# A change to a kernel

A Trainium2 kernel in raw Bass. Each change is traced through the code before it is run; then its result is given, and at the end why.

## The inputs

The reference program's inputs, by name, type and shape:

~~~text
x: float32 [8, 100, 512]
ctx_2048: float32 [8, 361, 512]
L0_attn_proj_in_w: float32 [512, 512]
L0_attn_proj_in_b: float32 [512]
L0_attn_proj_out_w: float32 [512, 512]
L0_attn_proj_out_b: float32 [512]
L0_attn_A: float32 [512, 16]
L0_attn_B_w: float32 [16, 512]
L0_attn_C_w: float32 [512, 16]
L0_attn_D_param: float32 [512]
L0_xattn_ln_w: float32 [512]
L0_xattn_ln_b: float32 [512]
L0_xattn_wq: float32 [2048, 512]
L0_xattn_wq_scale: float32 []
L0_xattn_q_in_scale: float32 [512]
L0_xattn_wqx: float32 [2048, 512]
L0_xattn_wqx_scale: float32 []
L0_xattn_qx_in_scale: float32 [512]
L0_xattn_wk: float32 [1024, 512]
L0_xattn_wk_scale: float32 []
L0_xattn_k_in_scale: float32 [512]
L0_xattn_wv: float32 [1024, 512]
L0_xattn_wv_scale: float32 []
L0_xattn_v_in_scale: float32 [512]
L0_xattn_w_kv_x: float32 [2048, 512]
L0_xattn_qln_w: float32 [128]
L0_xattn_qln_b: float32 [128]
L0_xattn_kln_w: float32 [128]
L0_xattn_kln_b: float32 [128]
L0_xattn_qxln_w: float32 [128]
L0_xattn_qxln_b: float32 [128]
L0_xattn_kxln_w: float32 [128]
L0_xattn_kxln_b: float32 [128]
L0_xattn_wproj: float32 [512, 4096]
L0_xattn_proj_w_scale: float32 []
L0_xattn_proj_in_scale: float32 []
L0_xattn_proj_smooth: float32 [4096]
L0_ffn_w1: float32 [2048, 512]
L0_ffn_b1: float32 [2048]
L0_ffn_w2: float32 [512, 2048]
L0_ffn_b2: float32 [512]
L1_attn_wq: float32 [512, 3072]
L1_attn_wkv_a: float32 [512, 192]
L1_attn_wkv_b: float32 [128, 4096]
L1_attn_wo: float32 [2048, 512]
L1_xattn_q_w: float32 [512, 512]
L1_xattn_q_b: float32 [512]
L1_xattn_k_w: float32 [512, 512]
L1_xattn_k_b: float32 [512]
L1_xattn_v_w: float32 [512, 512]
L1_xattn_v_b: float32 [512]
L1_xattn_k_img_w: float32 [512, 512]
L1_xattn_k_img_b: float32 [512]
L1_xattn_v_img_w: float32 [512, 512]
L1_xattn_v_img_b: float32 [512]
L1_xattn_o_w: float32 [512, 512]
L1_xattn_o_b: float32 [512]
L1_xattn_norm_q_w: float32 [512]
L1_xattn_norm_k_w: float32 [512]
L1_xattn_norm_k_img_w: float32 [512]
L1_ffn_w_gate_up: float32 [4096, 512]
L1_ffn_w_proj: float32 [512, 2048]
~~~

## The kernel

This version passes the check below. Parts that the changes do not touch are left out, as marked.

~~~python
import numpy as np
import concourse.bass as bass
from concourse import mybir
from contextlib import ExitStack
F32 = mybir.dt.float32
BF16 = mybir.dt.bfloat16
I16 = mybir.dt.int16
ACT = mybir.ActivationFunctionType
ALU = mybir.AluOpType
AX_X = mybir.AxisListType.X
P = 128
B, T, D = 8, 100, 512
N = B * T
C = D // P
HALF = N // 2
TC = 361
S = 16
# ... lines 18 to 41 left out
def layer_norm(nc, core, tag, src, dst, eps, affine=None, fetch=None):
# ... lines 43 to 48 left out
        mean_ready, cen_ready, sq_ready, var_ready, std_ready, inv_ready, scaled = (core.sem(f"{tag}_{n}") for n in (
            "mean_ready", "cen_ready", "sq_ready", "var_ready", "std_ready", "inv_ready", "scaled"))
# ... lines 51 to 54 left out
        def spread(t):
            return t.unsqueeze(1).broadcast_to([P, C, QUARTER])
# ... lines 57 to 119 left out
        def sb(name, shape, dt=F32):
            return ctx.enter_context(nc.sbuf_tensor(f"mix_{name}", shape, dt))
# ... lines 122 to 288 left out
TILES = [(0, P), (P, P), (2 * P, TC - 2 * P)]
# ... lines 290 to 292 left out
        def sb(name, shape, dt=F32):
            return ctx.enter_context(nc.sbuf_tensor(f"qi_{name}", shape, dt))
# ... lines 295 to 297 left out
        S_ = {n: core.sem(f"qi_{n}") for n in ("recip_done", "scaled", "clip_done", "exponent", "magic", "summed", "rounded")}
# ... lines 299 to 325 left out
                dve.tensor_tensor(total[:, r], y[:, r], m[:, r], ALU.add).then_inc(S_["summed"], 1)
# ... lines 327 to 331 left out
def quantised_attention_stage(nc, core, a):
    X, psum, ctxT = core.X, core.psum, core.ctx
    with ExitStack() as outer:
        xq = outer.enter_context(nc.sbuf_tensor("qa_xq", [P, 4, C, N], BF16))
        w_raw = outer.enter_context(nc.sbuf_tensor("qa_w_raw", [P, C, GW], F32))
        with ExitStack() as ctx:
            lno = ctx.enter_context(nc.sbuf_tensor("qa_lno", [P, C, N], F32))
# ... lines 339 to 350 left out
def grouped_attention(nc, core, a, xq, w_raw, ctx_in, w0_in):
    X, psum, ctxT = core.X, core.psum, core.ctx
    R2 = TILES[2][1]
    with ExitStack() as ctx:
        def sb(name, shape, dt=F32):
            return ctx.enter_context(nc.sbuf_tensor(f"qa_{name}", shape, dt))
        kv_raw = sb("kv_raw", [P, 2, C, 256])
        o_raw, smooth = sb("o_raw", [P, 4, D]), sb("smooth", [P, 4])
        w3 = sb("w3", [P, 2, 3, C, GW], BF16)
        o3 = sb("o3", [P, 2, 3, 4, D], BF16)
        qT, kT, kxT = sb("qT", [P, 4, T]), sb("kT", [P, T]), sb("kxT", [P, TC])
# ... lines 362 to 366 left out
        mx, nm, sums, rsum = sb("mx", [T, 4]), sb("nm", [T, 4]), sb("sums", [T, 4]), sb("rsum", [T, 4])
        prob = sb("prob", [T, 2, TC + T])
        pT = sb("pT", [P, 8, T])
# ... lines 370 to 372 left out
        S_ = {n: core.sem(f"qa_{n}") for n in (
            "w_in", "kv_in", "o_in", "sm_in", "scales",
            "w_scaled", "w_hi", "w_rest", "w_mid", "w_lo", "o_hi", "o_rest", "o_mid", "o_lo", "rsm_ready",
            "ctx_mm", "tok_mm", "tok_st", "tok_mv", "ctx_st", "stats_ready", "sd_ready", "recip_done",
            "rs_ready", "tok_rs", "ctx_nrm", "tok_nrm", "tt_mm", "tt_out", "tx_mm", "tx_out",
            "s_mm", "max_done", "nm_ready", "exp_done", "rsum_ready", "prob_ready", "pt_mm",
# ... lines 379 to 456 left out
            def scores(n):
                pe.wait_ge(S_["tt_out"], n + 1)
                pe.wait_ge(S_["tx_out"], n + 1)
                if not early(n, 1):
                    pe.wait_ge(S_["o_read"], n)
                for h in range(2):
                    pe.matmul(psum[0:T, 6 + h, 0:TC], qT[:, 2 + h, :], kxT[:, :], start=True, stop=True)
                    mm = pe.matmul(psum[0:T, 6 + h, TC:TC + T], qT[:, h, :], kT[:, :], start=True, stop=True)
                mm.then_inc(S_["s_mm"], 1)
            def turn_probs(n):
                pe.wait_ge(S_["prob_ready"], n + 1)
                for i, (t0, rows) in enumerate(TILES):
                    for h in range(2):
                        at = (2 * i + h) % 4
                        pe.transpose(psum[0:rows, 6 + i // 2, at * T:(at + 1) * T],
                                     prob[:, h, t0:t0 + rows], ident[0:T, 0:T])
                for h in range(2):
                    mm = pe.transpose(psum[0:T, 7, (2 + h) * T:(3 + h) * T], prob[:, h, TC:TC + T],
                                      ident[0:T, 0:T])
                mm.then_inc(S_["pt_mm"], 1)
# ... lines 477 to 518 left out
        def _(act):
# ... lines 520 to 530 left out
            def exps(n):
                act.wait_ge(S_["nm_ready"], n + 1)
                for h in range(2):
                    act.activation(prob[:, h, 0:TC], psum[0:T, 6 + h, 0:TC], ACT.Exp, scale=QK_SCALE,
                                   bias=nm[:, h:h + 1], accum_out=sums[:, h:h + 1])
                    last = act.activation(prob[:, h, TC:TC + T], psum[0:T, 6 + h, TC:TC + T], ACT.Exp,
                                          scale=QK_SCALE, bias=nm[:, 2 + h:3 + h], accum_out=sums[:, 2 + h:3 + h])
                last.then_inc(S_["exp_done"], 1)
                act.activation(spare[:, :], core.eps[1.0], ACT.Sqrt)
            def probs_out(n):
                act.wait_ge(S_["pt_mm"], n + 1)
                act.activation(pT[:, 0:4, :], psum[:, 6, 0:4 * T].rearrange("p (i t) -> p i t", t=T),
                               ACT.Copy).then_inc(S_["pt_out_act"], 1)
            def step(g, s, b, n):
# ... lines 545 to 554 left out
                for i, (_, rows) in enumerate(TILES):
                    last = act.activation(nrm_x[0:rows, i, :], psum[0:rows, i // 2, (i % 2) * 256:(i % 2) * 256 + P],
# ... lines 557 to 563 left out
        def _(dve):
            def split_w(g, slot, k):
# ... lines 566 to 571 left out
                at = 0
                for kind, width in zip(KINDS, KIND_COLS):
                    last = dve.tensor_scalar(w_raw[:, k, at:at + width], w_raw[:, k, at:at + width],
# ... lines 575 to 598 left out
            def token_stats(b, n):
# ... lines 600 to 604 left out
                for i in range(5):
                    last = dve.bn_aggr(mv[0:T, 3 + i, :], st[0:T, 3 + i, :])
                last.then_inc(S_["tok_mv"], 1)
            def context_stats(n):
# ... lines 609 to 615 left out
                for i, (_, rows) in enumerate(TILES):
                    last = dve.bn_aggr(mv[0:rows, i, :], st[0:rows, i, :])
                last.then_inc(S_["stats_ready"], 1)
            def normalise_heads(n):
# ... lines 620 to 626 left out
                for i, (bank, c0) in enumerate(token_at):
                    last = dve.tensor_scalar(nrm_t[:, i, :], psum[0:T, bank, c0:c0 + P], mv[0:T, 3 + i, 0:1],
                                             sd[0:T, 3 + i:4 + i], ALU.subtract, ALU.mult)
                last.then_inc(S_["tok_nrm"], 1)
            def maxima(n):
                dve.wait_ge(S_["s_mm"], n + 1)
                dve.reduce_max(mx[:, 0:2], psum[0:T, 6:8, 0:TC], AX_X)
                dve.reduce_max(mx[:, 2:4], psum[0:T, 6:8, TC:TC + T], AX_X).then_inc(S_["max_done"], 1)
                dve.wait_ge(S_["max_done"], n + 1)
                dve.tensor_scalar(nm[:, :], mx[:, :], -QK_SCALE, None, ALU.mult).then_inc(S_["nm_ready"], 1)
            def normalise_probs(n):
# ... lines 638 to 640 left out
                for h in range(2):
                    dve.tensor_scalar(prob[:, h, 0:TC], prob[:, h, 0:TC], rsum[:, h:h + 1], None, ALU.mult)
                    last = dve.tensor_scalar(prob[:, h, TC:TC + T], prob[:, h, TC:TC + T], rsum[:, 2 + h:3 + h],
                                             None, ALU.mult)
                last.then_inc(S_["prob_ready"], 1)
            def probs_out(n):
                dve.wait_ge(S_["pt_mm"], n + 1)
                dve.tensor_copy(pT[0:R2, 4:6, :], psum[0:R2, 7, 0:2 * T].rearrange("p (i t) -> p i t", t=T))
                dve.tensor_copy(pT[0:T, 6:8, :], psum[0:T, 7, 2 * T:4 * T].rearrange("p (i t) -> p i t", t=T)).then_inc(
                    S_["pt_out_dve"], 1)
# ... lines 651 to 702 left out
            last = G * B - 1
# ... lines 704 to 770 left out
def split_and_measure(nc, core, parts, raws, raw_in, half):
    with ExitStack() as ctx:
        def sb(name, shape, dt=F32):
            return ctx.enter_context(nc.sbuf_tensor(f"tf_{name}", shape, dt))
        rest, mag = sb("rest", [P, C, N]), sb("mag", [P, 2, F], BF16)
        sums = [sb(f"sums{i}", [P, raw.shape[1]]) for i, raw in enumerate(raws)]
        total, scale = sb("total", [P, 2]), sb("scale", [P, 2])
        S_ = {n: core.sem(f"tf_{n}") for n in (
            "hi", "left", "mid", "mag_ready", "totalled", "all_sum", "scale_ready")}
        block = ctx.enter_context(nc.Block())
        @block.scalar
        def _(act):
# ... lines 783 to 785 left out
            for i, raw in enumerate(raws):
                for k in range(raw.shape[1]):
# ... lines 788 to 791 left out
                    act.activation(mag[:, n % 2, 0:raw.shape[2]], raw[:, k, :], ACT.Abs,
                                   accum_out=sums[i][:, k:k + 1]).then_inc(S_["mag_ready"], 1)
# ... lines 794 to 823 left out
def ternary_feed_forward(nc, core, parts, raws, half):
    X, psum = core.X, core.psum
    LEAD = 3
    with ExitStack() as ctx:
        def sb(name, shape, dt=F32):
            return ctx.enter_context(nc.sbuf_tensor(f"tff_{name}", shape, dt))
# ... lines 830 to 834 left out
        S_ = {n: core.sem(f"tff_{n}") for n in (
            "low_ready", "w_ready", "zeroed", "h_mm", "hid_ready", "hi_ready", "rest_ready", "mid_ready", "h3_ready",
            "y_all", "y_out")}
# ... lines 838 to 845 left out
        def cols(j):
            return slice(j * P, (j + 1) * P) if isinstance(j, int) else bass.ds(j * P, P)
        def at(t, j):
# ... lines 849 to 889 left out
        def _(act):
            for half_at in range(2):
                def chunk(j, m, r, ahead):
                    act.wait_ge(S_["h_mm"], m + 1)
                    bias = core.param("b1", j) if isinstance(j, int) else core.params[:, bass.ds(j + PARAM_AT["b1"], 1)]
# ... lines 895 to 938 left out
FLT_EPS = float(np.finfo(np.float32).eps)
def gated_feed_forward(nc, core, parts, w, w_in):
    X, psum = core.X, core.psum
    with ExitStack() as ctx:
        def sb(name, shape, dt=F32):
            return ctx.enter_context(nc.sbuf_tensor(f"gf_{name}", shape, dt))
# ... lines 945 to 950 left out
        scaled = sb("scaled", [P, 2, HALF])
        S_ = {n: core.sem(f"gf_{n}") for n in (
            "zeroed", "h_mm", "gate_ready", "hid_ready", "hi_ready", "rest_ready", "mid_ready", "h3_ready",
            "y_all", "y_out", "sq_ready", "ssq_ready", "ssq_mm", "rms_ready", "inv_ready", "scaled_ready")}
        block = ctx.enter_context(nc.Block())
        @block.tensor
        def _(pe):
            def of(j, u, k):
                return w[:, bass.ds(j, 1), u, k * P:(k + 1) * P].rearrange("p j o -> p (j o)")
# ... lines 960 to 1001 left out
        def _(act):
            for half in range(2):
# ... lines 1004 to 1012 left out
                act.activation(rms[:, half, :], psum[:, 4, 0:HALF], ACT.Sqrt, scale=1.0 / F,
                               bias=core.eps[FLT_EPS]).then_inc(S_["rms_ready"], 1)
# ... lines 1015 to 1070 left out
NOPE, ROPE, LORA, HEADS = 128, 64, 128, 16
QUADS = HEADS // 4
LQ_COLS = 4 * NOPE + 4 * ROPE
LA_SCALE = float(1.0 / np.sqrt(NOPE + ROPE))
def latent_attention_stage(nc, core, a, Y, made, scratch):
# ... lines 1076 to 1081 left out
    X, psum = core.X, core.psum
# ... lines 1083 to 1095 left out
    with ExitStack() as ctx:
        def sb(name, shape, dt=F32):
            return ctx.enter_context(nc.sbuf_tensor(f"la_{name}", shape, dt))
# ... lines 1099 to 1104 left out
        qT, q_rot, kT = sb("qT", [P, 4, N]), sb("q_rot", [P, 2, N]), sb("kT", [P, 4, N])
        v, oT = sb("v", [T, B, 4 * P]), sb("oT", [P, 4, N])
        by_cos, by_sin = sb("by_cos", [P, 2, HALF]), sb("by_sin", [P, 2, HALF])
        mx, nm, sums, rsum = (sb(x, [T, 2, 4]) for x in ("mx", "nm", "sums", "rsum"))
        prob, pT = sb("prob", [T, 2, 4, T]), sb("pT", [T, 2, 4, T])
# ... lines 1110 to 1114 left out
        S_ = {n: core.sem(f"la_{n}") for n in (
            "wa_in", "tables_in", "wq_in", "wkv_in", "wo_in", "lat_mm", "lat_out", "krot_ready", "masks",
            "unit_mm", "act", "dve", "swap_ready", "s_mm", "max_done", "nm_ready", "exp_done", "rsum_ready",
            "prob_ready", "pt_mm", "pt_out", "o_mm", "o_out", "proj_mm", "proj_out", "copied",
            "gw_ready", "mag_ready", "sign_ready", "sum_mm", "scale_ready", "big_ready", "big_scale", "what_ready",
            "diff_ready", "made_ready", "stored")}
        block = ctx.enter_context(nc.Block())
        def cols(h):
# ... lines 1123 to 1150 left out
        def _(pe):
            ident = core.ident
            def scores(g, b):
                tok = slice(b * T, (b + 1) * T)
                for h in range(4):
                    out = psum[0:T, b % 2, h * T:(h + 1) * T]
                    pe.matmul(out, qT[:, h, tok], kT[:, h, tok], start=True, stop=False)
                    pe.matmul(out, q_rot[:, h // 2, tok], k_rot[:, h % 2, tok], start=False, stop=False)
                    mm = pe.matmul(out, ident_b[:, :], mask_b[:, :], start=False, stop=True)
                mm.then_inc(S_["s_mm"], 1)
# ... lines 1161 to 1182 left out
            with pe.Fori(0, QUADS) as g:
                pe.wait_ge(S_["wq_in"], 16 * g + 16)
                pe.wait_ge(S_["wkv_in"], 16 * g + 16)
                for q, (kind, i, h) in enumerate(units):
# ... lines 1187 to 1190 left out
                    if kind in ("q", "rot"):
                        at = i * NOPE if kind == "q" else 4 * NOPE + i * P
# ... lines 1193 to 1241 left out
        def _(act):
            def exps(g, b):
                n, r = g * B + b, b % 2
                act.wait_ge(S_["nm_ready"], n + 1)
                for h in range(4):
                    last = act.activation(prob[:, r, h, :], psum[0:T, r, h * T:(h + 1) * T], ACT.Exp, scale=LA_SCALE,
                                          bias=nm[:, r, h:h + 1], accum_out=sums[:, r, h:h + 1])
                last.then_inc(S_["exp_done"], 1)
# ... lines 1250 to 1262 left out
            act.activation(ident_b[:, :], core.ident[0:T, 0:T], ACT.Copy).then_inc(S_["masks"], 1)
            act.activation(spare[:, 0:1], core.eps[1.0], ACT.Copy).then_inc(S_["unit_mm"], 1)
            act.activation(spare[:, 1:2], core.eps[1.0], ACT.Copy).then_inc(S_["proj_mm"], 1)
            act.activation(spare[:, 3:4], core.eps[1.0], ACT.Copy).then_inc(S_["gw_ready"], 2)
            act.activation(Y[:, :, :], X[:, :, :], ACT.Copy).then_inc(S_["copied"], 1)
            with act.Fori(0, QUADS) as g:
                for q, (kind, i, h) in enumerate(units):
                    if takes_out[kind] == "act":
                        act.wait_ge(S_["unit_mm"], g * len(units) + q + 2)
                        act.activation((qT if kind == "q" else kT)[:, i, cols(h)], psum[:, q % RING, 0:HALF],
                                       ACT.Copy).then_inc(S_["act"], 1)
# ... lines 1274 to 1276 left out
                for b in range(B):
                    if b + 1 < B:
                        exps(g, b + 1)
                    act.wait_ge(S_["pt_mm"], g * B + b + 1)
                    act.activation(pT[:, b % 2], psum[0:T, 2 + b % 2, 0:4 * T].rearrange("p (h t) -> p h t", t=T),
                                   ACT.Copy).then_inc(S_["pt_out"], 1)
                magnitude_and_sign(g, 3)
        @block.vector
        def _(dve):
            def maxima(g, b):
                n, r = g * B + b, b % 2
                dve.wait_ge(S_["s_mm"], n + 1)
                dve.reduce_max(mx[:, r, :], psum[0:T, r, 0:4 * T].rearrange("p (h t) -> p h t", t=T), AX_X).then_inc(S_["max_done"], 1)
                dve.wait_ge(S_["max_done"], n + 1)
                dve.tensor_scalar(nm[:, r, :], mx[:, r, :], -LA_SCALE, None, ALU.mult).then_inc(S_["nm_ready"], 1)
# ... lines 1292 to 1317 left out
            def result_out(g, b):
                dve.wait_ge(S_["o_mm"], g * B + b + 1)
                dve.tensor_copy(oT[:, :, b * T:(b + 1) * T],
                                psum[:, 4 + b % 2, 0:4 * T].rearrange("p (h t) -> p h t", t=T)).then_inc(S_["o_out"], 1)
# ... lines 1322 to 1329 left out
            for h in range(2):
                for j in range(2):
                    rows = slice(j * ROPE, (j + 1) * ROPE)
                    dve.tensor_tensor(k_rot[rows, j, cols(h)], by_cos[rows, h, :], by_sin[rows, h, :],
                                      ALU.add).then_inc(S_["krot_ready"], 1)
# ... lines 1335 to 1337 left out
            for r0 in range(0, P, ROPE // 2):
                c0 = r0 ^ (ROPE // 2)
                dve.tensor_scalar(neg_swap[r0:r0 + ROPE // 2, c0:c0 + ROPE // 2],
                                  core.ident[r0:r0 + ROPE // 2, r0:r0 + ROPE // 2], -1.0, None, ALU.mult).then_inc(
                    S_["swap_ready"], 1)
            dve.memset(mx[:, 0, 0:1], 0.0).then_inc(S_["o_out"], 2)
            dve.memset(mx[:, 0, 1:2], 0.0).then_inc(S_["proj_out"], 2)
# ... lines 1345 to 1347 left out
            with dve.Fori(0, QUADS) as g:
                for q, (kind, i, h) in enumerate(units):
# ... lines 1350 to 1359 left out
                    elif kind == "swap":
                        dve.wait_ge(S_["dve"], unit_out(g, ("rot", i, h)))
                        dve.tensor_tensor(q_rot[:, i, cols(h)], by_cos[:, i, :], psum[:, q % RING, 0:HALF],
                                          ALU.add).then_inc(S_["dve"], 1)
# ... lines 1364 to 1371 left out
                for b in range(B):
# ... lines 1373 to 1375 left out
                    dve.wait_ge(S_["exp_done"], n + 1)
                    dve.reciprocal(rsum[:, r, :], sums[:, r, :]).then_inc(S_["rsum_ready"], 1)
# ... lines 1378 to 1383 left out
                for i in range(2 * C):
                    c, h = i // 2, i % 2
                    dve.wait_ge(S_["proj_mm"], g * 2 * C + i + 2)
                    dve.tensor_tensor(Y[:, c, cols(h)], Y[:, c, cols(h)], psum[:, 6 + i % 2, 0:HALF],
                                      ALU.add).then_inc(S_["proj_out"], 1)
# ... lines 1389 to 1394 left out
        def _(pool):
            def through(g, x):
# ... lines 1397 to 1401 left out
                pool.tensor_tensor(made[:, x], gw[:, r], diff[:, :, :], ALU.add).then_inc(S_["made_ready"], 1)
# ... lines 1403 to 1407 left out
            with pool.Fori(0, QUADS - 1) as g:
                quad(g)
                pool.wait_ge(S_["made_ready"], g * 4 + 6)
                pool.dma_start(scratch[bass.ds(g, 1)].rearrange("g j p x -> p (g j) x"),
# ... lines 1412 to 1415 left out
TXT = TC - IMG
HD = 32
IT_SCALE = float(1.0 / np.sqrt(np.float32(HD)))
def image_text_stage(nc, core, a):
    X = core.X
    with ExitStack() as outer:
        qn = outer.enter_context(nc.sbuf_tensor("it_qn", [P, C, N], F32))
        kT = outer.enter_context(nc.sbuf_tensor("it_kT", [P, C, B, TC], F32))
        v = outer.enter_context(nc.sbuf_tensor("it_v", [P, B, 3, D], F32))
        row = outer.enter_context(nc.sbuf_tensor("it_row", [B, D], F32))
        with nc.sbuf_tensor("it_context", [P, C, B * TC], F32) as ctxT:
            image_text_projections(nc, core, a, qn, kT, v, row, ctxT)
            core.release()
        oT = outer.enter_context(nc.sbuf_tensor("it_oT", [P, C, N], F32))
        image_text_attention(nc, core, a, qn, kT, v, row, oT)
        core.release()
def image_text_projections(nc, core, a, qn, kT, v, row, ctxT):
    X, psum = core.X, core.psum
    with ExitStack() as ctx:
        def sb(name, shape, dt=F32):
            return ctx.enter_context(nc.sbuf_tensor(f"itp_{name}", shape, dt))
        w = [sb(f"w{i}", [P, C, D]) for i in range(3)]
        sq, rms = sb("sq", [P, C, HALF]), sb("rms", [P, 2, HALF])
        S_ = {n: core.sem(f"itp_{n}") for n in ("w_q", "w_ki", "w_kt", "w_vi", "w_vt", "kq_mm", "kq_out", "sq_ready", "sq_summed",
                                                "ssq_mm", "rms_ready", "inv_ready", "normed", "v_mm", "v_out")}
# ... lines 1441 to 1444 left out
        def root(act, n):
# ... lines 1446 to 1448 left out
            act.activation(rms[:, n % 2, 0:width(groups[n])], psum[:, 4 + n % 2, 0:width(groups[n])], ACT.Sqrt,
                           scale=1.0 / D, bias=core.eps[1e-6]).then_inc(S_["rms_ready"], 1)
        def width(g):
            return HALF if g[0] == "q" else TC
        def dest(g, c):
            return qn[:, c, g[1] * HALF:(g[1] + 1) * HALF] if g[0] == "q" else kT[:, c, g[1], :]
        def dest_all(g):
            return qn[:, :, g[1] * HALF:(g[1] + 1) * HALF] if g[0] == "q" else kT[:, :, g[1], :]
        def segments(g):
            if g[0] == "q":
                return [(0, HALF, 0, "q_b", "nq_w")]
            return [(0, IMG, 1, "k_img_b", "nki_w"), (IMG, TC, 2, "k_b", "nk_w")]
        @block.sync
        def _(sp):
# ... lines 1463 to 1465 left out
            for b in range(B):
                sp.dma_start(ctxT[:, :, b * TC:(b + 1) * TC], a["context"][b]).then_inc(c_in[b], 16)
# ... lines 1468 to 1472 left out
        def _(pe):
# ... lines 1474 to 1480 left out
            for n, g in enumerate(groups):
# ... lines 1482 to 1486 left out
                for c in range(C):
# ... lines 1488 to 1490 left out
                    for x0, x1, wi, _, _ in segments(g):
                        for k in range(C):
                            src = X[:, k, g[1] * HALF:(g[1] + 1) * HALF] if g[0] == "q" \
                                else ctxT[:, k, g[1] * TC + x0:g[1] * TC + x1]
                            mm = pe.matmul(psum[:, q % 4, x0:x1], w[wi][:, k, c * P:(c + 1) * P], src,
# ... lines 1496 to 1501 left out
            for n, (b, i) in enumerate(v_units):
                if n == 3:
                    square_sum(len(groups) - 1)
                t0, rows = TILES[i]
                if n >= 2:
                    pe.wait_ge(S_["v_out"], n - 1)
                for k in range(C):
                    mm = pe.matmul(psum[0:rows, 6 + n % 2, :], ctxT[:, k, b * TC + t0:b * TC + t0 + rows],
# ... lines 1510 to 1512 left out
            for k in range(C):
                mm = pe.matmul(psum[0:B, 6, :], ctxT[:, k, IMG - 1::TC], w[0][:, k, :],
# ... lines 1515 to 1517 left out
        def _(act):
            for n, g in enumerate(groups):
                for c in range(C):
                    act.wait_ge(S_["kq_mm"], n * C + c + 1)
                    for x0, x1, _, bias, _ in segments(g):
                        last = act.activation(dest(g, c)[:, x0:x1], psum[:, (n * C + c) % 4, x0:x1], ACT.Identity,
                                              bias=core.param(bias, c))
                    last.then_inc(S_["kq_out"], 1)
# ... lines 1526 to 1530 left out
                    root(act, n - 1)
            for n, (b, i) in enumerate(v_units):
                if n == 3:
                    root(act, len(groups) - 1)
                rows = TILES[i][1]
                act.wait_ge(S_["v_mm"], n + 1)
                act.activation(v[0:rows, b, i, :], psum[0:rows, 6 + n % 2, :], ACT.Copy).then_inc(S_["v_out"], 1)
            act.wait_ge(S_["v_mm"], len(v_units) + 1)
            act.activation(row[:, :], psum[0:B, 6, :], ACT.Copy).then_inc(S_["v_out"], 1)
        @block.vector
        def _(dve):
            for n, g in enumerate(groups):
                dve.wait_ge(S_["sq_ready"], n + 1)
                for i, terms in enumerate((2, 1)):
                    into, other = sq[:, 0:terms, 0:width(g)], sq[:, terms:2 * terms, 0:width(g)]
                    if n + i:
                        dve.wait_ge(S_["sq_summed"], 2 * n + i)
                    dve.tensor_tensor(into, into, other, ALU.add).then_inc(S_["sq_summed"], 1)
                dve.wait_ge(S_["rms_ready"], n + 1)
                r = rms[:, n % 2, 0:width(g)]
                dve.reciprocal(r, r).then_inc(S_["inv_ready"], 1)
                dve.wait_ge(S_["inv_ready"], n + 1)
                for c in range(C):
                    for x0, x1, _, _, nw in segments(g):
                        last = dve.scalar_tensor_tensor(dest(g, c)[:, x0:x1], dest(g, c)[:, x0:x1], core.param(nw, c),
                                                        r[:, x0:x1], ALU.mult, ALU.mult)
                last.then_inc(S_["normed"], 1)
            dve.wait_ge(S_["v_out"], len(v_units))
            dve.memset(v[0:1, :, 2, :], 0.0)
def image_text_attention(nc, core, a, qn, kT, v, row, oT):
# ... lines 1561 to 1593 stand in the diff
                sp.dma_start(v_last[0:1, b, :], row[b:b + 1, :]).then_inc(S_["last_in"], 16)
            sp.dma_start(w_o[:, :, :], a["it_o"]).then_inc(S_["wo_in"], 16)
# ... lines 1596 to 1668 stand in the diff
                    pe.wait_ge(S_["proj_out"], i - 3)
                for k in range(C):
                    mm = pe.matmul(psum[:, i % 4, 0:HALF], w_o[:, k, c * P:(c + 1) * P], oT[:, k, h * HALF:(h + 1) * HALF],
                                   start=(k == 0), stop=(k == C - 1))
# ... lines 1673 to 1755 stand in the diff
                xs = X[:, c, h * HALF:(h + 1) * HALF]
                dve.scalar_tensor_tensor(xs, psum[:, i % 4, 0:HALF], core.param("o_b", c), xs, ALU.add,
# ... lines 1758 to 1769 stand in the diff
        block = ctx.enter_context(nc.Block())
        @block.sync
        def _(sp):
            sp.dma_start(a["out"], core.X[:, :, :]).then_inc(stored, 16)
            sp.wait_ge(stored, 16)
def build(nc, a, stages="ABCDEF"):
    with ExitStack() as ctx:
        core = Core(nc)
        core.psum = ctx.enter_context(nc.psum_tensor("psum", [P, 8, 512], F32))
        core.bank = [core.psum[:, i, :] for i in range(8)]
        def sb(name, shape, dt=F32):
            return ctx.enter_context(nc.sbuf_tensor(name, shape, dt))
        core.X = sb("X", [P, C, N])
        core.params = sb("params", [P, NPARAM])
        core.ident, core.avg = sb("ident", [P, P]), sb("avg", [P, P])
        core.ones = sb("ones", [P, P])
        core.same64 = sb("same64", [P, P], BF16)
        consts = sb("consts", [P, 5])
        core.eps = {1e-5: consts[:, 0:1], 1e-6: consts[:, 1:2], 1.0: consts[:, 2:3],
                    float(np.finfo(np.float32).eps): consts[:, 3:4], -1.0: consts[:, 4:5]}
        core.param = lambda name, c=0: core.params[:, PARAM_AT[name] + c:PARAM_AT[name] + c + 1]
        scratch = nc.dram_tensor("gf_ternary", (QUADS, 4, P, 3 * D // 2), F32, kind="Internal").ap()
        load_stage(nc, core, a)
        core.release()
        if "A" in stages:
            mixer_stage(nc, core, a)
            core.release()
            layer_norm(nc, core, "ln_mix", core.X, core.X, 1e-5)
            core.release()
        if "B" in stages:
            with nc.sbuf_tensor("context", [P, C, B * TC], F32) as core.ctx:
                quantised_attention_stage(nc, core, a)
        if "C" in stages:
            with ExitStack() as inner:
                raws = [inner.enter_context(nc.sbuf_tensor(f"tf_raw{i}", shape, F32))
                        for i, shape in enumerate(([P, C, F], [P, FC, D]))]
# ... lines 1806 to 1817 left out
        elif "B" in stages:
            layer_norm(nc, core, "ln_qa", core.X, core.X, 1e-5)
            core.release()
        if "D" in stages:
            with nc.sbuf_tensor("residual", [P, C, N], F32) as Y, \
                    nc.sbuf_tensor("gf_made", [P, 4, 3, D], BF16) as made:
# ... lines 1824 to 1835 left out
        if "F" in stages:
            with nc.sbuf_tensor("gf_w", [P, FC, 3, D], BF16) as w:
# ... lines 1838 to 1845 left out
        elif "E" in stages:
# ... lines 1847 to 1852 left out
def columns(v):
    v = np.asarray(v)
    return np.broadcast_to(v.reshape(1, 1), (P, 1)) if v.size == 1 else v.reshape(-1, P).T
# ... lines 1856 to 1871 left out
def latent_queries(w):
    w = w.reshape(D, QUADS, 4, NOPE + ROPE)
    plain, rot = w[..., :NOPE], w[..., NOPE:]
    return np.stack([k_major(np.concatenate([x[:, g].reshape(D, -1) for x in (plain, rot[..., EVEN_ODD])],
                                            axis=1)) for g in range(QUADS)])
def latent_kv(w):
    w = w.reshape(LORA, QUADS, 4, 2, NOPE)
    return np.ascontiguousarray(w.transpose(1, 0, 3, 2, 4).reshape(QUADS, LORA, 2 * D))
def gated_weights(w_gate_up, w_proj):
    up = w_gate_up.reshape(2, FC, P, C, P).transpose(1, 4, 0, 3, 2).reshape(FC, P, 2, D)
    return np.concatenate([up, w_proj.T.reshape(FC, P, 1, D)], axis=2).reshape(QUADS, FC // QUADS, P, 3, D)
def lay_out(i):
    i = {k: np.asarray(v) for k, v in i.items()}
    l0, l1 = "L0_xattn_", "L1_xattn_"
    src = dict(proj_in_b="L0_attn_proj_in_b", proj_out_b="L0_attn_proj_out_b", D_param="L0_attn_D_param",
# ... lines 1887 to 1896 left out
    for name in PARAM_WIDTHS:
        cols = columns(i[src[name]])
        if name == "smooth":
            cols = cols.reshape(P, 2, 8, 2).transpose(0, 2, 1, 3).reshape(P, 32)
        packed.append(cols)
    x = i["x"].reshape(N, D)
    cos, sin = rotary_tables()
    return dict(
        x=k_major(x.T), params=np.ascontiguousarray(np.concatenate(packed, axis=1)),
        ident=np.eye(P, dtype=np.float32),
# ... lines 1907 to 1914 left out
        la_o=np.ascontiguousarray(i["L1_attn_wo"].reshape(QUADS, 4, P, D).transpose(0, 2, 1, 3)),
# ... lines 1916 to 1918 left out
        context=np.ascontiguousarray(i["ctx_2048"].reshape(B, TC, C, P).transpose(0, 3, 2, 1)),
        qa_w=repeat_first(group_major([(i[l0 + "wq"], 256), (i[l0 + "wk"], 128), (i[l0 + "wv"], 128), (i[l0 + "wqx"], 256)])),
        qa_kv=repeat_first(group_major([(i[l0 + "w_kv_x"][:1024], 128), (i[l0 + "w_kv_x"][1024:], 128)])),
        qa_o=repeat_first(i[l0 + "wproj"].T.reshape(2, 8, 2, P, D).transpose(1, 3, 0, 2, 4).reshape(8, P, 4, D)),
        qa_smooth=repeat_first(i[l0 + "proj_smooth"].reshape(2, 8, 2, P).transpose(1, 3, 0, 2).reshape(8, P, 4)),
    )
def kernel(**inputs):
# ... lines 1926 to 1929 left out
    aps = {n: nc.dram_tensor(f"in_{n}", v.shape, mybir.dt.from_np(v.dtype), kind="ExternalInput").ap()
           for n, v in arrays.items()}
# ... lines 1932 to 1936 left out
~~~

## The check

Each version is built for the chip and then run in the instruction-level simulator with its race detector on. The run must end, and the outputs must be finite and agree with the reference within bounds. A version can fail by a data race, a semaphore race, a deadlock, NaN or inf, wrong values, a read of memory that it has not written, or a refusal by the build. The simulator fills memory that was never written with NaN and refuses most reads of bytes that still belong to an earlier tile. The race detector takes semaphore waits and drains, with what follows from them, as order. Queue order serves between TensorE's matmuls and transposes, except in the row-tile case below; on another engine it does not order a compute instruction's write after an earlier compute instruction's read, whatever the distance. It also counts as data races, when nothing orders them, two engines on one PSUM bank and 32-partition quadrant, reads included; two matmuls from different row tiles of one tiling mode into one bank and quadrant; and two Pool instructions in which different Q7 cores both read or both write the same 16 partitions, the cores being counted from each operand's start partition. A wait on an engine's compute instruction covers its earlier compute instructions. Most reads of SBUF or PSUM bytes last written under another tensor's name are refused, padding included.

## Change 1, to the kernel above

~~~diff
--- before.py
+++ after.py
@@ -1561,33 +1561,26 @@
     X, psum = core.X, core.psum
     PAIRS = HEADS // 2
     R2 = TILES[2][1]
+    LAST = B * PAIRS - 1
+    AT_ROOT = 400
+    turns = {3: 0, 4: 1, 5: 2, 6: 3}
     with ExitStack() as ctx:
         def sb(name, shape, dt=F32):
             return ctx.enter_context(nc.sbuf_tensor(f"it_{name}", shape, dt))
         w_o = sb("w_o", [P, C, D])
         v_last = sb("v_last", [1, B, D])
         vb = sb("vb", [P, C])
-        q = sb("q", [P, 2, C, 4, T])
         mx, nm = sb("mx", [T, 2, 4]), sb("nm", [T, 2, 4])
         sums, rs = sb("sums", [T, 2, 2, HEADS]), sb("rs", [T, 2, HEADS])
+        rs_wide = sb("rs_wide", [T, 2, HEADS, HD])
         prob, pT = sb("prob", [T, 2, 2, TC]), sb("pT", [P, 2, 6, T])
-        o, o_img, o_txt = sb("o", [T, D]), sb("o_img", [T, D]), sb("o_txt", [T, D])
+        r_all = sb("r_all", [P, 2, C, T])
+        o_raw, o_sum = sb("o_raw", [P, 2, C, T]), sb("o_sum", [P, C, T])
         S_ = {n: core.sem(f"it_{n}") for n in (
-            "wo_in", "last_in", "vb_ready", "q_ready", "s_mm", "max_done", "nm_ready", "exp_done", "pt_mm",
-            "pt_act", "pt_dve", "o_mm", "rs_ready", "o_parts", "o_out", "ot_mm", "ot_out", "proj_mm", "proj_out")}
-        def batches(engine, batch):
-            batch(0, 0)
-            batch(1, 1)
-            with engine.Fori(1, B // 2 - 1) as pair:
-                batch(pair * 2, 0)
-                batch(pair * 2 + 1, 1)
-            batch(B - 2, 0)
-            batch(B - 1, 1)
-        def is_first(b):
-            return isinstance(b, int) and b == 0
-        def is_last(b):
-            return isinstance(b, int) and b == B - 1
+            "wo_in", "last_in", "vb_ready", "s_mm", "max_done", "nm_ready", "exp_done", "pt_mm", "pt_out", "o_mm",
+            "o_act", "o_dve", "rs_ready", "wide_ready", "r_out", "scaled", "summed", "o_out", "proj_mm", "proj_out")}
         block = ctx.enter_context(nc.Block())
+        order = [(b, p) for b in range(B) for p in range(PAIRS)]
         @block.sync
         def _(sp):
             for b in range(B):
@@ -1596,73 +1589,70 @@
         @block.tensor
         def _(pe):
             ident = core.ident
-            def of(t, b):
-                return t[:, b] if isinstance(b, int) else t[:, bass.ds(b, 1)].rearrange("p b t -> p (b t)")
-            def scores(b, s, p):
-                if p == 0:
-                    pe.wait_ge(S_["q_ready"], b + 1)
+            def turn_roots(p, c):
+                for seg in range(2):
+                    mm = pe.transpose(psum[:, 2 * (p % 2) + seg, AT_ROOT:AT_ROOT + T],
+                                      rs_wide[:, seg, 4 * c:4 * c + 4, :].rearrange("t h d -> t (h d)"), ident[0:T, 0:T])
+                return mm
+            def scores(b, p):
                 for j in range(2):
                     h = 2 * p + j
-                    mm = pe.matmul(psum[0:T, 2 * (p % 2) + j, 0:TC], q[:, s, h // 4, h % 4, :], of(kT[:, h // 4], b),
-                                   start=True, stop=True)
+                    rows = slice((h % 4) * HD, (h % 4 + 1) * HD)
+                    mm = pe.matmul(psum[0:T, 2 * (p % 2) + j, 0:TC], qn[rows, h // 4, b * T:(b + 1) * T],
+                                   kT[rows, h // 4, b, :], start=True, stop=True)
+                if b and p in turns:
+                    pe.wait_ge(S_["wide_ready"], b)
+                    mm = turn_roots(p, turns[p])
                 mm.then_inc(S_["s_mm"], 1)
             def weigh(b, p):
-                n = b * PAIRS + p
-                pe.wait_ge(S_["pt_act"], n + 1)
-                pe.wait_ge(S_["pt_dve"], n + 1)
-                if p == 0 and is_first(b):
+                pe.wait_ge(S_["pt_out"], b * PAIRS + p + 1)
+                if p == 0 and b == 0:
                     pe.wait_ge(S_["last_in"], 16 * B)
                 elif p == 0:
-                    pe.wait_ge(S_["o_parts"], b * 2)
+                    pe.wait_ge(S_["o_act"], b)
+                    pe.wait_ge(S_["o_dve"], b)
+                c, slot = p // 2, p % 2
+                def pieces(j):
+                    h = 2 * p + j
+                    rows, cols = slice((h % 4) * HD, (h % 4 + 1) * HD), slice(h * HD, (h + 1) * HD)
+                    return psum[rows, 6, c * T:(c + 1) * T], psum[rows, 7, c * T:(c + 1) * T], cols
+                for i in range(2):
+                    for j in range(2):
+                        img, _, cols = pieces(j)
+                        pe.matmul(img, v[:, b, i, cols], pT[:, slot, 2 * i + j, :], start=(i == 0), stop=False)
                 for j in range(2):
-                    h = 2 * p + j
-                    cols = slice(h * HD, (h + 1) * HD)
-                    for i in (0, 1):
-                        pe.matmul(psum[0:T, 6, cols], pT[:, p % 2, 2 * i + j, :], of(v[:, :, i, cols], b),
-                                  start=(i == 0), stop=False)
-                    pe.matmul(psum[0:T, 6, cols], pT[0:1, p % 2, 4 + j, :], of(v_last[0:1, :, cols], b),
-                              start=False, stop=True)
-                    mm = pe.matmul(psum[0:T, 7, cols], pT[0:R2, p % 2, 4 + j, :], of(v[0:R2, :, 2, cols], b),
-                                   start=True, stop=True)
+                    _, txt, cols = pieces(j)
+                    pe.matmul(txt, v[0:R2, b, 2, cols], pT[0:R2, slot, 4 + j, :], start=True, stop=True)
+                for j in range(2):
+                    img, _, cols = pieces(j)
+                    mm = pe.matmul(img, v_last[0:1, b, cols], pT[0:1, slot, 4 + j, :], start=False, stop=True)
                 if p == PAIRS - 1:
                     mm.then_inc(S_["o_mm"], 1)
-            def turn_result(b):
-                pe.wait_ge(S_["o_out"], b + 1)
-                for c in range(C):
-                    mm = pe.transpose(psum[:, 4, c * T:(c + 1) * T], o[:, c * P:(c + 1) * P], ident[0:T, 0:T])
-                mm.then_inc(S_["ot_mm"], 1)
-            def batch(b, s):
-                for p in range(PAIRS):
-                    n = b * PAIRS + p
-                    if p == 3 and not is_first(b):
-                        pe.wait_ge(S_["pt_act"], n)
-                        turn_result(b - 1)
-                    pe.wait_ge(S_["exp_done"], n + 1)
-                    if p + 2 < PAIRS:
-                        scores(b, s, p + 2)
-                    elif not is_last(b):
-                        scores(b + 1, 1 - s, p + 2 - PAIRS)
-                    if not (is_first(b) and p == 0):
-                        pe.wait_ge(S_["pt_act"], n)
-                        pe.wait_ge(S_["pt_dve"], n)
-                    if p == 3 and not is_first(b):
-                        pe.wait_ge(S_["ot_out"], b * 1)
-                    for j in range(2):
-                        for i, (t0, rows) in enumerate(TILES):
-                            mm = pe.transpose(psum[0:rows, 4 + i // 2, (2 * (i % 2) + j) * T:(2 * (i % 2) + j + 1) * T],
-                                              prob[:, p % 2, j, t0:t0 + rows], ident[0:T, 0:T])
-                    mm.then_inc(S_["pt_mm"], 1)
-                    if p > 0:
-                        weigh(b, p - 1)
-                    elif not is_first(b):
-                        weigh(b - 1, PAIRS - 1)
-            scores(0, 0, 0)
-            scores(0, 0, 1)
-            batches(pe, batch)
+            def turn_probs(n, p):
+                if n:
+                    pe.wait_ge(S_["pt_out"], n)
+                for j in range(2):
+                    for i, (t0, rows) in enumerate(TILES):
+                        mm = pe.transpose(psum[0:rows, 4 + i // 2, (2 * (i % 2) + j) * T:(2 * (i % 2) + j + 1) * T],
+                                          prob[:, p % 2, j, t0:t0 + rows], ident[0:T, 0:T])
+                mm.then_inc(S_["pt_mm"], 1)
+            scores(0, 0)
+            scores(0, 1)
+            for n, (b, p) in enumerate(order):
+                pe.wait_ge(S_["exp_done"], n + 1)
+                if n + 2 <= LAST:
+                    scores(*order[n + 2])
+                turn_probs(n, p)
+                if n:
+                    weigh(*order[n - 1])
             weigh(B - 1, PAIRS - 1)
-            turn_result(B - 1)
+            pe.wait_ge(S_["wide_ready"], B)
+            for p, c in turns.items():
+                if p >= 5:
+                    pe.wait_ge(S_["r_out"], (B - 1) * C + c - 1)
+                turn_roots(p, c).then_inc(S_["s_mm"], 1)
             pe.wait_ge(S_["wo_in"], 16)
-            pe.wait_ge(S_["ot_out"], B)
+            pe.wait_ge(S_["o_out"], B)
             for i in range(2 * C):
                 c, h = i // 2, i % 2
                 if i >= 4:
@@ -1673,83 +1663,76 @@
                 mm.then_inc(S_["proj_mm"], 1)
         @block.scalar
         def _(act):
-            def exps(b, s, p):
-                n, r = b * PAIRS + p, p % 2
+            def result_out(b):
+                act.wait_ge(S_["o_mm"], b + 1)
+                if b:
+                    act.wait_ge(S_["scaled"], b)
+                act.activation(o_raw[:, 1], psum[:, 7, 0:4 * T].rearrange("p (c t) -> p c t", t=T),
+                               ACT.Copy).then_inc(S_["o_act"], 1)
+            for n, (b, p) in enumerate(order):
+                r = p % 2
                 act.wait_ge(S_["nm_ready"], n + 1)
+                if n >= 2:
+                    act.wait_ge(S_["pt_mm"], n - 1)
                 for j in range(2):
                     for seg, (x0, x1) in enumerate(((0, IMG), (IMG, TC))):
                         at, h = 2 * seg + j, 2 * p + j
                         last = act.activation(prob[:, r, j, x0:x1], psum[0:T, 2 * r + j, x0:x1], ACT.Exp, scale=IT_SCALE,
-                                              bias=nm[:, r, at:at + 1], accum_out=sums[:, s, seg, h:h + 1])
+                                              bias=nm[:, r, at:at + 1], accum_out=sums[:, b % 2, seg, h:h + 1])
                 last.then_inc(S_["exp_done"], 1)
-            def batch(b, s):
-                for p in range(PAIRS):
-                    if p + 1 < PAIRS:
-                        exps(b, s, p + 1)
-                    elif not is_last(b):
-                        exps(b + 1, 1 - s, 0)
-                    act.wait_ge(S_["pt_mm"], b * PAIRS + p + 1)
-                    act.activation(pT[:, p % 2, 0:4, :], psum[:, 4, 0:4 * T].rearrange("p (i t) -> p i t", t=T),
-                                   ACT.Copy).then_inc(S_["pt_act"], 1)
-            exps(0, 0, 0)
-            batches(act, batch)
+                if p == 1 and b:
+                    result_out(b - 1)
+            result_out(B - 1)
         @block.vector
         def _(dve):
-            def spread(b, s):
-                for j in range(4):
-                    rows = slice(j * HD, (j + 1) * HD)
-                    src = qn[rows, :, b * T:(b + 1) * T] if isinstance(b, int) else qn[rows, :, bass.ds(b * T, T)]
-                    last = dve.tensor_copy(q[rows, s, :, j, :], src)
-                last.then_inc(S_["q_ready"], 1)
-            def maxima(b, p):
-                n, r = b * PAIRS + p, p % 2
+            def roots_out(p, c, b):
+                if b:
+                    dve.wait_ge(S_["summed"], b)
+                dve.tensor_copy(r_all[:, :, c, :], psum[:, 2 * (p % 2):2 * (p % 2) + 2, AT_ROOT:AT_ROOT + T]).then_inc(
+                    S_["r_out"], 1)
+            def maxima(n):
+                b, p = order[n]
+                r = p % 2
                 dve.wait_ge(S_["s_mm"], n + 1)
                 dve.reduce_max(mx[:, r, 0:2], psum[0:T, 2 * r:2 * r + 2, 0:IMG], AX_X)
                 dve.reduce_max(mx[:, r, 2:4], psum[0:T, 2 * r:2 * r + 2, IMG:TC], AX_X).then_inc(S_["max_done"], 1)
+                if b and p in turns:
+                    roots_out(p, turns[p], b - 1)
                 dve.wait_ge(S_["max_done"], n + 1)
                 dve.tensor_scalar(nm[:, r, :], mx[:, r, :], -IT_SCALE, None, ALU.mult).then_inc(S_["nm_ready"], 1)
-            def divide(b, s):
+            def roots(b):
+                dve.wait_ge(S_["exp_done"], (b + 1) * PAIRS)
+                dve.reciprocal(rs[:, :, :], sums[:, b % 2]).then_inc(S_["rs_ready"], 1)
+                dve.wait_ge(S_["rs_ready"], b + 1)
+                dve.tensor_copy(rs_wide[:, :, :, :], rs[:, :, :].unsqueeze(3).broadcast_to([T, 2, HEADS, HD])).then_inc(
+                    S_["wide_ready"], 1)
+            def probs_out(n):
+                dve.wait_ge(S_["pt_mm"], n + 1)
+                dve.tensor_copy(pT[:, n % 2, 0:4, :], psum[:, 4, 0:4 * T].rearrange("p (i t) -> p i t", t=T))
+                dve.tensor_copy(pT[0:R2, n % 2, 4:6, :],
+                                psum[0:R2, 5, 0:2 * T].rearrange("p (i t) -> p i t", t=T)).then_inc(S_["pt_out"], 1)
+            def result_out(b):
                 dve.wait_ge(S_["o_mm"], b + 1)
-                dve.reciprocal(rs[:, :, :], sums[:, s]).then_inc(S_["rs_ready"], 1)
-                dve.wait_ge(S_["rs_ready"], b + 1)
-                if not is_first(b):
-                    dve.wait_ge(S_["o_out"], b * 1)
-                for seg, part in enumerate((o_img, o_txt)):
-                    dve.tensor_tensor(part[:, :].rearrange("t (h d) -> t h d", d=HD),
-                                      psum[0:T, 6 + seg, :].rearrange("t (h d) -> t h d", d=HD),
-                                      rs[:, seg, :].unsqueeze(2).broadcast_to([T, HEADS, HD]), ALU.mult).then_inc(
-                        S_["o_parts"], 1)
-            def result_out(b):
-                dve.wait_ge(S_["ot_mm"], b + 1)
-                dst = oT[:, :, b * T:(b + 1) * T] if isinstance(b, int) else oT[:, :, bass.ds(b * T, T)]
-                dve.tensor_tensor(dst, psum[:, 4, 0:4 * T].rearrange("p (c t) -> p c t", t=T),
-                                  vb[:, :].unsqueeze(2).broadcast_to([P, C, T]), ALU.add).then_inc(S_["ot_out"], 1)
-            def batch(b, s):
-                for p in range(PAIRS):
-                    if p + 1 < PAIRS:
-                        maxima(b, p + 1)
-                    elif not is_last(b):
-                        maxima(b + 1, 0)
-                    dve.wait_ge(S_["pt_mm"], b * PAIRS + p + 1)
-                    dve.tensor_copy(pT[0:R2, p % 2, 4:6, :],
-                                    psum[0:R2, 5, 0:2 * T].rearrange("p (i t) -> p i t", t=T)).then_inc(S_["pt_dve"], 1)
-                    if p == 0 and not is_first(b):
-                        divide(b - 1, 1 - s)
-                    if p == 2 and not is_first(b):
-                        result_out(b - 1)
-                    if p == 4 and not is_last(b):
-                        spread(b + 1, 1 - s)
+                if b:
+                    dve.wait_ge(S_["scaled"], b)
+                dve.tensor_copy(o_raw[:, 0], psum[:, 6, 0:4 * T].rearrange("p (c t) -> p c t", t=T)).then_inc(S_["o_dve"], 1)
             v_b, v_img_b = (core.params[:, PARAM_AT[x]:PARAM_AT[x] + C] for x in ("v_b", "v_img_b"))
-            dve.memset(q[:, 0], 0.0).then_inc(S_["vb_ready"], 1)
-            dve.wait_ge(S_["vb_ready"], 1)
-            spread(0, 0)
-            dve.memset(q[:, 1], 0.0).then_inc(S_["vb_ready"], 1)
             dve.tensor_tensor(vb[:, :], v_b, v_img_b, ALU.add).then_inc(S_["vb_ready"], 1)
-            dve.wait_ge(S_["vb_ready"], 3)
-            maxima(0, 0)
-            batches(dve, batch)
-            divide(B - 1, 1)
+            maxima(0)
+            maxima(1)
+            for n, (b, p) in enumerate(order):
+                if n + 2 <= LAST:
+                    maxima(n + 2)
+                probs_out(n)
+                if p == 0 and b:
+                    roots(b - 1)
+                if p == 1 and b:
+                    result_out(b - 1)
+            roots(B - 1)
             result_out(B - 1)
+            for i, (p, c) in enumerate(turns.items()):
+                dve.wait_ge(S_["s_mm"], LAST + 2 + i)
+                roots_out(p, c, B - 1)
             for i in range(2 * C):
                 c, h = i // 2, i % 2
                 dve.wait_ge(S_["proj_mm"], i + 1)
@@ -1758,12 +1741,17 @@
                                          ALU.add).then_inc(S_["proj_out"], 1)
         @block.gpsimd
         def _(pool):
-            def batch(b, s):
-                pool.wait_ge(S_["o_parts"], b * 2 + 2)
-                if not is_first(b):
-                    pool.wait_ge(S_["ot_mm"], b * 1)
-                pool.tensor_tensor(o[:, :], o_img[:, :], o_txt[:, :], ALU.add).then_inc(S_["o_out"], 1)
-            batches(pool, batch)
+            pool.wait_ge(S_["vb_ready"], 1)
+            for b in range(B):
+                pool.wait_ge(S_["r_out"], (b + 1) * C)
+                pool.wait_ge(S_["o_act"], b + 1)
+                pool.wait_ge(S_["o_dve"], b + 1)
+                pool.tensor_tensor(r_all[:, :, :, :], o_raw[:, :, :, :], r_all[:, :, :, :], ALU.mult).then_inc(S_["scaled"], 1)
+                pool.wait_ge(S_["scaled"], b + 1)
+                pool.tensor_tensor(o_sum[:, :, :], r_all[:, 0], r_all[:, 1], ALU.add).then_inc(S_["summed"], 1)
+                pool.wait_ge(S_["summed"], b + 1)
+                pool.tensor_tensor(oT[:, :, b * T:(b + 1) * T], o_sum[:, :, :],
+                                   vb[:, :].unsqueeze(2).broadcast_to([P, C, T]), ALU.add).then_inc(S_["o_out"], 1)
 def store_stage(nc, core, a):
     stored = core.sem("stored")
     with ExitStack() as ctx:
~~~

### Trace

1. Hunks in order.
 - Setup: drops `q`, `o`, `o_img`, `o_txt` and the `Fori` helper; adds `rs_wide`, `r_all`, `o_raw`, `o_sum`, `turns`, `AT_ROOT = 400`, `order`, and new semaphores.
 - Tensor: scores contract 32 rows of `qn`/`kT` into banks 0-3. `turn_roots` transposes `rs_wide` into columns 400:500 of those banks. `weigh` now writes the transposed result into banks 6 and 7. The tail is rewritten.
 - Scalar: exps in a flat loop; copies bank 7 to `o_raw[:, 1]`.
 - Vector: new `roots_out`, `roots`, `probs_out`; `result_out` is rewritten; spread and divide go.
 - Pool: multiply, add, bias add into `oT`.

2. Space. Removed: `q` 2*4*4*100*4 = 12800 bytes and three 2048-byte tiles, 18944 in all. Added: `rs_wide` 4096, `r_all` 3200, `o_raw` 3200, `o_sum` 1600, 12096 in all. The total shrinks. The stage's semaphores go from 19 to 20.

3. Score matmuls. `qn[rows, h // 4, ...]` is [32, 100] and `kT[rows, h // 4, b, :]` is [32, 361], both starting at 32*(h % 4); the output is [100, 361]. Head h holds those 32 features, so dropping the zero-padded `q` leaves the product unchanged. Starts 0/32/64/96 are legal row positions by the Trainium skill (TensorE: Matmul & The Clock Gate). Do two row tiles meet in one bank? Even p gives h % 4 = 0 and 1 in banks 0 and 1; odd p gives 2 and 3 in banks 2 and 3. p = 2 gives h = 4, 5, again 0 and 1. Each bank sees one 32-row tile only. `turn_roots` has K = 100, a full-height tile, which is another tiling mode.

4. Root columns. Scores fill 0:361, roots 400:500, under 512. The score groups are closed before the transpose clears any bits. The transpose takes `rs_wide[:, seg, 4c:4c+4, :]` as [100, 128] to [128, 100]; partition (h % 4)*32 + d receives head h's reciprocal, with c = h // 4. `weigh` places head h at those partitions with c = p // 2 = h // 4, so the layouts agree. Segment 0 is image in bank 6, segment 1 text in bank 7.

5. Accumulation in `weigh`. The Trainium skill (PSUM — Partial Sum Buffer) says a starting matmul clears the bank's bits on the quadrants it writes. For p = 0, j = 0 starts in quadrant 0 and j = 1 in quadrant 1, so interleaving i and j clears nothing open. Quadrant 0 starts again at p = 2, after head 0's last matmul with `v_last`. Text groups in bank 7 are single matmuls. The K = 1 matmuls always sit at row 0, in a mode other than the 128-row ones. All quadrants times c = 0..3 are written before the [128, 400] reads.

6. Banks 0-3 across engines. `scores(n+2)` follows `pe.wait_ge(S_["exp_done"], n + 1)`; exps(n) waited `nm_ready`, whose increment follows both maxima and `roots_out` on the vector queue. A wait covers earlier instructions, so the roots read is finished before ACT reads that bank and before PE rewrites it. The same chain releases `mx` and `nm` slots, since `maxima(n+2)` waits for `s_mm` n+3.

7. Banks 4-5, `prob` and `pT`. `turn_probs(n)` waits `pt_out` n. ACT rewrites `prob` slot p % 2 after `pt_mm` n-1, meaning turn n-2 is finished. `probs_out(n)` writes pT slot n % 2 after `pt_mm` n+1; `weigh(n-2)` precedes that transpose in PE order. PAIRS = 8, so p % 2 equals n % 2. `weigh` itself waits `pt_out` for its own pair.

8. Banks 6-7. o_mm reaches b when `weigh(b-1, 7)` ends at PE trip (b, 0). ACT reads bank 7 and DVE bank 6; `weigh(b, 0)` at trip (b, 1) waits `o_act` >= b and `o_dve` >= b. No overlap remains.

9. Does that pair of waits lock? For b = 1: PE trip n = 9 issues `scores(1, 3)` (`wide_ready` >= 1, from `roots(0)` at DVE trip 8, which needs `exp_done` 8 and `pt_mm` 9, both earlier), then `turn_probs`, then `weigh(1, 0)`. DVE trip 9 needs `s_mm` 12 and `pt_mm` 10, both issued by PE before that `weigh`, then increments `o_dve`. ACT at n = 9 needs `o_mm` 1 from PE trip 8. For b = 2, `roots_out` for batch 1 waits `summed` 1; Pool batch 0 needs `r_out` 4, reached at `maxima` of (1, 6), and `o_act`/`o_dve` 1. All earlier, so the cycle does not form.

10. `rs`, `rs_wide`, `sums`. `reciprocal` rewriting `rs` follows an `exp_done` wait, which descends from `nm_ready` of a vector instruction after the previous broadcast copy; that orders the write after the read. `rs_wide` is rewritten after `s_mm` for the (b, 6) transposes was waited on. `sums` slot b % 2 is reused two batches later, after `nm_ready` values that follow `roots(b)`.

11. Pool chain. The multiply waits `r_out` (b+1)*4, `o_act` and `o_dve`. `roots_out` for the next batch waits `summed`; both `o_raw` writers wait `scaled`. Is `o_sum` rewritten before the bias add of batch b-1 has read it? The wait on `scaled` b+1 is met by a Pool instruction issued after that add, so it covers it. Every Pool operand starts at partition 0 in SBUF, so cores match. `vb` is guarded by `vb_ready` 1, now the only increment.

12. Tail. LAST = 63; `s_mm` is 64 after scores, then 65..68; DVE waits LAST+2+i = 65..68. p = 3 writes banks 2-3 and p = 4 banks 0-1, after `exp_done` 64. p = 5 waits `r_out` 29, the p = 3 copy; p = 6 waits 30. `result_out(7)` waits `scaled` 7 and `roots_out` waits `summed` 7, both from batch 6, whose `r_out` 28 is already there. The projection waits `o_out` 8, which follows `r_out` 32, so banks 0-3 are free.

13. First writers. `r_all`, `o_raw`, `o_sum`, `rs_wide` are each written in full before reads under their names. `qn` and `kT` come from the projection block; the body of `core.release()` between the stages is left out.

14. Weighing. No fault stands. The riskiest access is the 32-row score matmul sharing banks with neighbours; the index `2 * (p % 2) + j` keeps one row tile per bank and closes it. The builder's acceptance of a start at partition 96 is the residual doubt. The forecast is a pass.

Verdict before the run: it passes the check (chance of passing: 83 in 100).

### Result

The version passed the check. It also gave the right result on a Trainium2 chip.

## Why change 1 passed

A near version failed with a data race:

~~~text
RaceCondition: Single-core race (core 0)
WRITE(it_r_all) without proper synchronization with prior op READ(it_r_all) which is Pool instruction #284, but this WRITE is only synchronized with Pool instructions through #283.
Prior Instruction I-15316 :  PL TensorTensor wait:S[it_scaled]>=1 out=[dt.float32@it_o_sum_set:[[400, 128], [1, 400]]] in=[dt.float32@it_r_all_set:[[800, 128], [1, 400]], dt.float32@it_r_all_set+400:[[800, 128], [1, 400]]] op=AluOpType.add  update:S[it_summed]++1
[cut]
~~~

From that version to this one:

~~~diff
--- before.py
+++ after.py
@@ -1688,5 +1688,5 @@
             def roots_out(p, c, b):
                 if b:
-                    dve.wait_ge(S_["scaled"], b)
+                    dve.wait_ge(S_["summed"], b)
                 dve.tensor_copy(r_all[:, :, c, :], psum[:, 2 * (p % 2):2 * (p % 2) + 2, AT_ROOT:AT_ROOT + T]).then_inc(
                     S_["r_out"], 1)
~~~

The likeliest break was reuse of the single `r_all` buffer. Pool reads it twice per batch: the multiply rewrites it in place and increments `scaled`; the add then reads `r_all[:, 0]` and `r_all[:, 1]` into `o_sum` and increments `summed`. On the vector engine, `roots_out` overwrites `r_all[:, :, c, :]` for the next batch. It now starts with `dve.wait_ge(S_["summed"], b)`, so the add of the previous batch has finished.

The near version waited on `scaled`, which covers only the multiply. Its message fits: the prior READ is Pool #284, the add with `wait:S[it_scaled]>=1`, output `it_o_sum_set` and update `it_summed`, while the write is synchronised only through #283, likely the multiply. The writing instruction is not printed; it is likely the `roots_out` copy for batch 1, the first with `b` nonzero.

The deciding rule comes from the message and the code: a write on one engine must be ordered after another engine's last read of the same bytes, and a wait covers nothing issued after the awaited instruction. The Trainium architecture page agrees that engines synchronise only through semaphores.

The later wait forms no cycle. Pool batch 0 needs `r_out` 4, `o_act` 1 and `o_dve` 1, all met before the first `roots_out` with `b` = 1.

The trace in hindsight. The forecast was right. Step 11 decided it, with "`roots_out` for the next batch waits `summed`"; step 9 shows that this wait cannot lock. Recounts agree: 18944 bytes removed against 12096 added, 19 semaphores against 20, tail waits 65..68, and `r_out` 29 and 30. Step 14 named the 32-row score matmuls as riskiest; the near version shows the `r_all` reuse as a place where one changed name fails. The build's acceptance of partition 96, left as a doubt, is settled by the pass, and the chip run also gave the right result. Step 13 rests on the left-out body of `core.release()`.

To carry over. When a buffer is rewritten in place by one engine and then read again before another engine refills it, check that what the refill waits on covers the last reader, not only the in-place write.
